# A change to a kernel

A Trainium2 kernel in raw Bass. Each change is traced through the code before it is run; then its result is given, and at the end why.

## The inputs

The reference program's inputs, by name, type and shape:

~~~text
x: float32 [4, 256, 128]
ctx_1024: float32 [4, 512, 128]
mask_1xSxS2_bk1: bool [1, 256, 512]
L0_xattn_Wq: float32 [128, 1024]
L0_xattn_bq: float32 [1024]
L0_xattn_Wk: float32 [128, 1024]
L0_xattn_bk: float32 [1024]
L0_xattn_Wv: float32 [128, 1024]
L0_xattn_bv: float32 [1024]
L0_xattn_Wo: float32 [1024, 128]
L0_xattn_bo: float32 [128]
L0_ffn_w_gate: float32 [128, 8]
L0_ffn_b_gate: float32 [8]
L0_ffn_W1: float32 [8, 128, 512]
L0_ffn_b1: float32 [8, 512]
L0_ffn_W2: float32 [8, 512, 128]
L0_ffn_b2: float32 [8, 128]
~~~

## The kernel

This version passes the check below. Parts that the changes do not touch are left out, as marked.

~~~python
from contextlib import ExitStack
import concourse.bass as bass
from concourse import mybir
from concourse.alu_op_type import AluOpType as ALU
ACT = mybir.ActivationFunctionType
AX = mybir.AxisListType
F32 = mybir.dt.float32
BF16 = mybir.dt.bfloat16
I32 = mybir.dt.int32
U8 = mybir.dt.uint8
P = 128
BANK = 512
# ... lines 13 to 16 left out
def xattn_moe(nc, x, ctx_in, mask, Wq, bq, Wk, bk, Wv, bv, Wo, bo,
              w_gate, b_gate, W1, b1, W2, b2, out):
    B, S, D = x.shape
    SK = ctx_in.shape[1]
    HD = Wq.shape[1]
    DH = 64
    H = HD // DH
    E = w_gate.shape[1]
    F = W1.shape[2]
    QT = S // P
    NT = B * QT
    N = NT * P
    FT = HD // P
    HC = F // P
    SCALE = DH ** -0.5
# ... lines 32 to 41 stand in the diff
        def sem(name):
            return stack.enter_context(nc.semaphore(name))
        banks = [stack.enter_context(nc.psum_tensor(f"bank{i}", [P, BANK], F32)) for i in range(8)]
        score_bank = [[banks[0], banks[1]], [banks[2], banks[3]]]
        turn_bank = [banks[4], banks[5]]
        work_bank = banks[6]
        out_bank = banks[7]
        x_bank = turn_bank
        q0_bank = banks[0:3]
        tail_bank = banks[3]
# ... lines 52 to 58 stand in the diff
        ctx_all = sb("ctx_all", [P, SK // P, D])
        wq_sb = sb("wq_sb", [P, HD])
# ... lines 61 to 64 left out
        NB = 3 * FT + E * HC
# ... lines 66 to 68 left out
        w1_sb = sb("w1_sb", [P, E, F])
        w2_sb = sb("w2_sb", [P, E, HC * D])
        b2_wide = sb("b2_wide", [P, E, D])
        ident = sb("ident", [P, P])
        ident_bf = sb("ident_bf", [P, P], BF16)
        ones = sb("ones", [P, P])
        ones_bf = sb("ones_bf", [P, P], BF16)
        before = sb("before", [P, P], BF16)
        minus_half = sb("minus_half", [P, NT])
# ... lines 78 to 83 stand in the diff
        stats = sb("stats", [P, NT, nc.vector.BN_STATS_DIM])
        mean_var = sb("mean_var", [P, NT, nc.vector.BN_AGGR_DIM])
        var_eps = sb("var_eps", [P, NT])
        rstd = sb("rstd", [P, NT])
# ... lines 88 to 90 left out
        bias_T = sb("bias_T", [P, NB])
# ... lines 92 to 100 left out
        zero_padded = sb("zero_padded", [P, FT * 2 * SK])
# ... lines 102 to 104 left out
        VO_BLOCKS = H * SK // P
# ... lines 106 to 115 left out
        token_rows = sb("token_rows", [P, NT, ROW])
# ... lines 117 to 124 left out
        chosen = sb("chosen", [P, QT])
        onehot = sb("onehot", [P, QT, E], BF16)
        seen = sb("seen", [P, E], BF16)
        ranks = sb("ranks", [P, QT, E])
# ... lines 129 to 145 stand in the diff
        slot_normed = flat[:, TILES * (ROW + P):TILES * (ROW + P + D)].rearrange("p (t d) -> p t d", d=D)
        plus_b2 = flat[:, TILES * (ROW + P + 2 * D):TILES * (ROW + P + 2 * D) + 2 * D].rearrange("p (t d) -> p t d", d=D)
# ... lines 148 to 155 stand in the diff
        mask_loaded, tail_loaded, biases_loaded = map(sem, ("mask_loaded", "tail_loaded", "biases_loaded"))
        wq_loaded, wk_loaded, wv_loaded, wo_loaded, bo_loaded = map(sem, ("wq_loaded", "wk_loaded", "wv_loaded", "wo_loaded", "bo_loaded"))
        router_loaded, experts_loaded = sem("router_loaded"), sem("experts_loaded")
        cleared, consts_made, more_consts = sem("cleared"), sem("consts_made"), sem("more_consts")
        var_ready, rstd_ready, normed_ready, x_bo_ready = map(sem, ("var_ready", "rstd_ready", "normed_ready", "x_bo_ready"))
        tail_filled, tail_drained = sem("tail_filled"), sem("tail_drained")
        bias_filled, bias_ready, flag_filled = sem("bias_filled"), sem("bias_ready"), sem("flag_filled")
        x_filled, x_drained, q0_filled, q0_drained = map(sem, ("x_filled", "x_drained", "q0_filled", "q0_drained"))
        far_min_ready, flag_ready, zeros_ready = sem("far_min_ready"), sem("flag_ready"), sem("zeros_ready")
        dve_done = sem("dve_done")
        x1_ready = sem("x1_ready")
        var2_ready, rstd2_ready, h_ready = sem("var2_ready"), sem("rstd2_ready"), sem("h_ready")
        normed2_filled, normed2_drained, logits_filled, logits_drained, ranks_filled, ranks_drained = map(
            sem, ("normed2_filled", "normed2_drained", "logits_filled", "logits_drained", "ranks_filled", "ranks_drained"))
# ... lines 170 to 177 stand in the diff
        tokens_ready = sem("tokens_ready")
        def semaphores(name):
            return {signal: sem(f"{name}_{signal}") for signal in (
                "ctx_loaded", "mask_ready", "filled", "drained", "odd_drained", "scored", "max_ready",
                "exp_done", "inv_ready", "normalised", "turn_filled", "turn_drained", "out_filled", "centered", "wide_normalised", "dve_done")}
# ... lines 183 to 191 left out
        def steps(W):
# ... lines 193 to 202 left out
            for b in range(B):
# ... lines 204 to 211 left out
                for j in range(QT):
                    for g in range(groups(W)):
# ... lines 214 to 220 left out
                        if W != SK and b == 0 and j == 0:
                            yield from rotating([("q", 1, 2)])
                            yield "inverse", now, 0
# ... lines 224 to 229 stand in the diff
                        if spread:
                            yield "center", now
                        if g == 0 and j == 1 and b >= 1:
                            yield "normalise", b - 1
# ... lines 234 to 239 stand in the diff
                        yield ("wide_normalise" if spread else "inverse"), now, 1
                        if g == 0 and j == 1 and b >= 1:
# ... lines 242 to 259 left out
                if b == B - 1:
                    yield "last_turn", held, 0
# ... lines 262 to 279 stand in the diff
                    yield "turn", held, 0
                    yield "turn", held, 1
# ... lines 282 to 285 left out
        def work_until(W, stage):
            count = 0
# ... lines 288 to 293 left out
        def _(sp):
# ... lines 295 to 312 left out
            sp.dma_start(w2_sb[:].rearrange("p e (c d) -> p e c d", d=D),
                         W2.rearrange("e (c p) d -> p e c d", p=P)).then_inc(experts_loaded, 16)
            sp.dma_start(b2_wide[:], b2.partition_broadcast(P)).then_inc(experts_loaded, 16)
            sp.wait_ge(flag_ready, 1)
            flag = sp.value_load(short_flag[0:1, 0:1], min_val=0, max_val=1)
            with sp.If(flag == 0):
                for b in range(B):
# ... lines 320 to 331 stand in the diff
            pool.memset(ones[:], 1.0).then_inc(consts_made, 1)
            pool.memset(minus_half[:], -0.5).then_inc(consts_made, 1)
            pool.wait_ge(cleared, 1)
            pool.affine_select(out=ident[:], in_=ident[:], compare_op=ALU.not_equal, fill=1.0, base=0,
                               pattern=[[-1, P]], channel_multiplier=1).then_inc(consts_made, 1)
            pool.memset(zero_padded[:, 0:FT * SK], 0.0).then_inc(zeros_ready, 1)
# ... lines 338 to 343 left out
            pool.memset(zero_padded[:, FT * SK + DVE_ZEROS:2 * FT * SK], 0.0).then_inc(zeros_ready, 1)
            pool.memset(empty_row[:], 0.0).then_inc(cleared, 1)
            pool.memset(ones_bf[:], 1.0).then_inc(more_consts, 1)
            pool.wait_ge(cleared, 2)
            pool.memset(empty_row[:, :, INDEX], float(N)).then_inc(more_consts, 1)
            pool.iota(falling[:], [[0, QT], [-1, E]], base=E, channel_multiplier=0,
# ... lines 350 to 355 stand in the diff
                      allow_small_or_imprecise_dtypes=True).then_inc(more_consts, 1)
            pool.iota(token_rows[:, :, INDEX].rearrange("p (b j) -> p b j", j=QT), [[S, B], [1, QT]], base=0,
                      channel_multiplier=QT, allow_small_or_imprecise_dtypes=True).then_inc(more_consts, 1)
            pool.memset(seen[:], 0.0).then_inc(more_consts, 1)
            pool.wait_ge(more_consts, 1)
# ... lines 361 to 373 left out
            def scatter_rows(k):
                if k == 0:
                    pool.wait_ge(regions_cleared, 32)
# ... lines 377 to 383 stand in the diff
                    hidden_keys = mask_u8[:, j, SK - W:SK].unsqueeze(1).to_broadcast([P, HB, W])
                    last = pool.tensor_scalar(mask_bias[:, j, :].rearrange("p (h w) -> p h w", w=W),
                                              hidden_keys, MASKED, None, ALU.mult)
# ... lines 387 to 399 left out
            flag = pool.value_load(short_flag[0:1, 0:1], min_val=0, max_val=1)
            with pool.If(flag == 1):
                attention(TAIL, short)
            with pool.Else():
# ... lines 404 to 427 stand in the diff
        def _(act):
            act.dma_start(wq_sb[:], Wq).then_inc(wq_loaded, 16)
            act.dma_start(bias_rows[0:FT, :], bq.rearrange("(m p) -> m p", p=P)).then_inc(biases_loaded, 16)
            act.dma_start(bias_rows[FT:2 * FT, :], bk.rearrange("(m p) -> m p", p=P)).then_inc(biases_loaded, 16)
            act.dma_start(bias_rows[2 * FT:3 * FT, :], bv.rearrange("(m p) -> m p", p=P)).then_inc(biases_loaded, 16)
            act.dma_start(bias_rows[3 * FT:NB, :], b1.rearrange("e (c p) -> (e c) p", p=P)).then_inc(biases_loaded, 16)
            act.dma_start(bo_wide[:], bo.partition_broadcast(P).unsqueeze(1)).then_inc(bo_loaded, 16)
            for i in range(2):
                act.wait_ge(x_filled, i + 1)
                act.activation(normed_T[:, i * BANK:(i + 1) * BANK], x_bank[i][:], ACT.Copy).then_inc(x_drained, 1)
            def gate_sums(k):
                act.wait_ge(gate_max_ready, k + 1)
                for j in range(len(ROUTED[k])):
# ... lines 441 to 446 stand in the diff
                def exponentials(n, r):
# ... lines 448 to 450 left out
                    for i in range(HB):
                        c = slice(i * W, (i + 1) * W)
                        last = act.activation(probs[:, n % 2, r, c], score_bank[n % 2][r][:, c], ACT.Exp,
                                              bias=neg_max[:, n % 2, r, i:i + 1],
# ... lines 455 to 469 left out
                for kind, at, *rest in steps(W):
# ... lines 471 to 482 left out
                    elif kind == "last_turn":
                        turns += 1
                        act.wait_ge(signals["turn_filled"], turns)
# ... lines 486 to 517 stand in the diff
        def _(pe):
            def queries(bank, b, m0):
                for m in range(m0, m0 + 2):
# ... lines 521 to 532 stand in the diff
            last.then_inc(x_filled, 1)
            pe.wait_ge(biases_loaded, 64)
            pe.transpose(work_bank[:, 0:NB], bias_rows[:], ident[0:NB, 0:NB]).then_inc(bias_filled, 1)
# ... lines 536 to 558 left out
            def gate_logits(k):
# ... lines 560 to 562 left out
                for j in range(len(ROUTED[k])):
                    last = pe.matmul(work_bank[:, j * E:(j + 1) * E], normed2_T[:, j * P:(j + 1) * P], wg_sb[:],
                                     start=True, stop=True)
# ... lines 566 to 572 stand in the diff
                for j in range(len(ROUTED[k])):
                    ranked = ranks_bank(k)[:, j * E:(j + 1) * E]
                    pe.matmul(ranked, before[:], onehot[:, j, :], start=True, stop=False)
                    for i in range(j):
# ... lines 577 to 582 stand in the diff
                count = turns = odd = 0
                free_when = {}
                count_at = {}
                def claim(bank, *reads):
                    for signal, value in free_when.get(id(bank), ()):
                        pe.wait_ge(signal, value)
                    free_when[id(bank)] = reads
# ... lines 590 to 666 left out
                def output(b, j, g, r):
# ... lines 668 to 672 left out
                    base = 0 if W == SK else (b % 2) * 8
# ... lines 674 to 680 left out
                for kind, at, *rest in steps(W):
                    if kind == "work":
                        work(at, rest[0])
                    elif kind == "score":
                        score(*at)
# ... lines 686 to 692 stand in the diff
                        claim(normed2_bank(at), (normed2_drained, at + 1))
                        transpose_rows(at)
                    elif kind == "logits":
                        claim(work_bank, (logits_drained, at + 1))
# ... lines 697 to 704 left out
            with pe.Else():
                attention(SK, full)
# ... lines 707 to 740 stand in the diff
                    hidden_tile(i)
                    result_tile(i - 1)
                    from_tile(i + 1)
# ... lines 744 to 754 stand in the diff
        @block.vector
        def _(dve):
            def chained(signal):
                links = 0
                def after(instruction):
                    nonlocal links
                    links += 1
                    instruction.then_inc(signal, 1)
                    dve.wait_ge(signal, links)
                return after
            after = chained(dve_done)
            dve.memset(zero_padded[:, FT * SK:FT * SK + DVE_ZEROS], 0.0).then_inc(zeros_ready, 1)
            x_flat = x_tok[:].rearrange("p b j d -> p (b j) d")
            def statistics_half(i):
                tiles = range(i * NT // 2, (i + 1) * NT // 2)
# ... lines 770 to 834 left out
            def wide(column, n):
                return column[:, 0:n].unsqueeze(2).to_broadcast([P, n, E])
# ... lines 837 to 843 stand in the diff
                                  bg_wide[:].to_broadcast([P, n, E]), ALU.add).then_inc(logits_drained, 1)
                dve.wait_ge(logits_drained, k + 1)
                after(dve.tensor_reduce(gate_max[:, 0:n], logits[:, 0:n, :], AX.X, ALU.max))
# ... lines 847 to 853 left out
            def place(k, after):
# ... lines 855 to 862 left out
                dve.scalar_tensor_tensor(out=row_of[:, t:t + n], in0=chosen[:, 0:n], scalar=float(N), in1=rank[:, 0:n],
                                         op0=ALU.mult, op1=ALU.add).then_inc(rows_ready, 1)
                if k == len(ROUTED) - 1:
                    return
# ... lines 867 to 872 stand in the diff
                count = 0
                after = chained(signals["dve_done"])
                def work(stage, bank):
# ... lines 876 to 905 left out
                for kind, at, *rest in steps(W):
# ... lines 907 to 918 left out
                        dve.tensor_copy(probs_T[:, rest[0], :], turn_bank[rest[0]][:]).then_inc(signals["turn_drained"], 1)
# ... lines 920 to 952 left out
                    elif kind == "h_T":
                        drain_normed(at)
                    elif kind == "logits":
# ... lines 956 to 961 stand in the diff
                attention(TAIL, short)
# ... lines 963 to 991 stand in the diff
                return e
            def finish_tile(i, e):
                dve.wait_ge(y_filled, i + 1)
# ... lines 995 to 1008 stand in the diff
                    next_e = prepare_after(i)
                    finish_tile(i - 1, before_e)
# ... lines 1011 to 1024 stand in the diff
_INS = ["x", "ctx_1024", "mask_1xSxS2_bk1", "L0_xattn_Wq", "L0_xattn_bq", "L0_xattn_Wk", "L0_xattn_bk",
# ... lines 1026 to 1038 left out
    shape = arrays["in_x"].shape
# ... lines 1040 to 1043 left out
~~~

## The check

Each version is built for the chip and then run in the instruction-level simulator with its race detector on. The run must end, and the outputs must be finite and agree with the reference within bounds. A version can fail by a data race, a semaphore race, a deadlock, NaN or inf, wrong values, a read of memory that it has not written, or a refusal by the build. The simulator fills memory that was never written with NaN and refuses most reads of bytes that still belong to an earlier tile.

## Change 1, to the kernel above

~~~diff
--- before.py
+++ after.py
@@ -32,10 +32,13 @@
     MEAN, RSTD, PROB, INDEX = D, D + 1, D + 2, D + 3
     ROW = D + 4
     TILES = NT + E - 1
+    EARLY_BATCHES = B - 2
+    EARLY = 3
+    ALL = EARLY + TILES
     ROUTED = [[QT * b + j for j in range(QT)] for b in range(B - 1)] + [[QT * (B - 1) + j] for j in range(QT)]
     SPARE = TILES - NT
     DVE_ZEROS = FT * SK * 5 // 8
-    assert D == P and FT * 2 == H and QT == 2 and F == BANK and SPARE * P <= N
+    assert EARLY <= EARLY_BATCHES * QT <= NT - EARLY and D == P and FT * 2 == H and QT == 2 and F == BANK and SPARE * P <= N
     with ExitStack() as stack:
         def sb(name, shape, dt=F32):
             return stack.enter_context(nc.sbuf_tensor(name, shape, dt))
@@ -52,7 +55,7 @@
         def normed2_bank(k):
             return work_bank if k < B - 1 else banks[1]
         def ranks_bank(k):
-            return work_bank if k < B - 1 else turn_bank[0]
+            return work_bank if k < B - 1 else banks[3]
         x_tok = sb("x_tok", [P, B, QT, D])
         mask_u8 = sb("mask_u8", [P, QT, SK], U8)
         ctx_tail = sb("ctx_tail", [P, 2, D])
@@ -78,6 +81,7 @@
         falling = sb("falling", [P, QT, E])
         thresholds = sb("thresholds", [1, E, E])
         upto = sb("upto", [1, E, E])
+        full_at = sb("full_at", [1, E, E])
         tile_index = sb("tile_index", [1, TILES, E])
         tile_row = sb("tile_row", [1, TILES])
         empty_row = sb("empty_row", [P, 1, ROW])
@@ -129,17 +133,28 @@
         rank = sb("rank", [P, QT])
         row_of = sb("row_of", [P, NT], I32)
         pairs = sb("pairs", [1, E, E])
-        tiles_of = sb("tiles_of", [1, E])
+        early_counts = sb("early_counts", [1, E])
+        full_of = sb("full_of", [1, E])
+        end_full = sb("end_full", [1, E])
+        start_full = sb("start_full", [1, E])
+        start_early = sb("start_early", [1, E])
+        end_early = sb("end_early", [1, E])
+        early_of = sb("early_of", [1, E + 1])
+        early_step = sb("early_step", [1, E])
+        late_tile_row = sb("late_tile_row", [1, TILES])
+        all_of = sb("all_of", [1, E])
+        late_of = sb("late_of", [1, E])
+        late_less_step = sb("late_less_step", [1, E])
         end_of = sb("end_of", [1, E])
         passed = sb("passed", [1, TILES, E])
         passed_tiles = sb("passed_tiles", [1, TILES, E])
         expert_f = sb("expert_f", [1, TILES])
         first_f = sb("first_f", [1, TILES])
         row_f = sb("row_f", [1, TILES])
-        expert_of = sb("expert_of", [1, TILES], I32)
-        first_row = sb("first_row", [1, TILES], I32)
+        expert_of = sb("expert_of", [1, ALL], I32)
+        first_row = sb("first_row", [1, ALL], I32)
         used_tiles = sb("used_tiles", [1, 1], I32)
-        assert VO_BLOCKS * D >= TILES * (ROW + P + 2 * D) + 2 * D and FT * 2 * SK >= 5 * F
+        assert VO_BLOCKS * D >= TILES * (ROW + P + 2 * D) + 2 * D and FT * 2 * SK >= 5 * F + EARLY * D
         flat = vo[:].rearrange("p t d -> p (t d)")
         tile_rows = flat[:, 0:TILES * ROW].rearrange("p (t d) -> p t d", d=ROW)
         rows_T = flat[:, TILES * ROW:TILES * (ROW + P)]
@@ -148,8 +163,20 @@
         results = flat[:, TILES * (ROW + P + D):TILES * (ROW + P + 2 * D)].rearrange("p (t d) -> p t d", d=D)
         w1_stage = zero_padded[:, 0:3 * F].rearrange("p (i f) -> p i f", i=3)
         hidden = zero_padded[:, 3 * F:5 * F].rearrange("p (i f) -> p i f", i=2)
+        results_early = zero_padded[:, 5 * F:5 * F + EARLY * D].rearrange("p (t d) -> p t d", d=D)
         b1_stage = sb("b1_stage", [P, 3, HC])
-        token_of = sb("token_of", [P, TILES], I32)
+        token_of = sb("token_of", [P, ALL], I32)
+        tile_rows_early = sb("tile_rows_early", [P, EARLY, ROW])
+        slot_normed_early = sb("slot_normed_early", [P, EARLY, D])
+        rows_T_early = sb("rows_T_early", [P, EARLY * P])
+        def rows_at(i, columns):
+            return tile_rows_early[:, i, columns] if i < EARLY else tile_rows[:, i - EARLY, columns]
+        def slot_normed_at(i):
+            return slot_normed_early[:, i, :] if i < EARLY else slot_normed[:, i - EARLY, :]
+        def rows_T_at(i):
+            return rows_T_early[:, i * P:(i + 1) * P] if i < EARLY else rows_T[:, (i - EARLY) * P:(i - EARLY + 1) * P]
+        def results_at(i):
+            return results_early[:, i, :] if i < EARLY else results[:, i - EARLY, :]
         out_rows = out.rearrange("b s d -> (b s) d")
         regions = nc.dram_tensor("regions", [(E + 1) * N, ROW], F32).ap()
         x_loaded = [sem("x_loaded0"), sem("x_loaded1")]
@@ -170,8 +197,11 @@
         gate_max_ready, gate_sum_ready = sem("gate_max_ready"), sem("gate_sum_ready")
         counts_filled = sem("counts_filled")
         onehot_ready, seen_ready, rows_ready, table_ready = map(sem, ("onehot_ready", "seen_ready", "rows_ready", "table_ready"))
-        regions_cleared, scattered = sem("regions_cleared"), sem("scattered")
-        tile_loaded = [sem(f"tile_loaded{i}") for i in range(TILES)]
+        regions_cleared, scattered_early, scattered = sem("regions_cleared"), sem("scattered_early"), sem("scattered")
+        early_counts_filled, early_table_ready, early_staged = map(
+            sem, ("early_counts_filled", "early_table_ready", "early_staged"))
+        early_counts_ready = sem("early_counts_ready")
+        tile_loaded = [sem(f"tile_loaded{i}") for i in range(ALL)]
         slot_ready, turned, turn_drained = sem("slot_ready"), sem("turned"), sem("turn_drained")
         staged, hid_filled, relu_done = sem("staged"), sem("hid_filled"), sem("relu_done")
         y_filled, plus_ready, result_ready, result_scattered = map(sem, ("y_filled", "plus_ready", "result_ready", "result_scattered"))
@@ -224,6 +254,8 @@
                             yield "inverse", now, 1
                             held = now
                             continue
+                        if g == 0 and j == 0 and b == B - 1:
+                            yield "early_counts", b
                         if held:
                             yield "turn", held, 0
                             yield "turn", held, 1
@@ -234,6 +266,8 @@
                         if room:
                             yield "work", room.pop(0), work_bank
                         yield "inverse", now, 0
+                        if g == 0 and j == 0 and b == B - 1:
+                            yield "early_table", b
                         if held:
                             yield "out", held, 0
                             yield "out", held, 1
@@ -262,18 +296,27 @@
                     yield "last_turn", held, 1
                     yield "logits", b - 1
                     yield "out", held, 0
+                    yield "early_slots", 0
+                    yield "early_slots", 1
                     yield "out", held, 1
+                    yield "early_turn", 0
+                    yield "early_stage", 0
                     yield "normalise", b
                     yield "ln2", B
                     yield "h_T", b
                     yield "rank", b - 1
+                    yield "early_hidden", 0
                     yield "normalise", B
                     yield "logits", b
+                    yield "early_turn", 1
+                    yield "early_stage", 1
                     yield "h_T", B
                     yield "rank", b
                     yield "scatter", b - 1
                     yield "scatter", b
                     yield "logits", B
+                    yield "early_slots", 2
+                    yield "early_result", 0
                     yield "rank", B
                     yield "scatter", B
                 elif W == SK:
@@ -320,12 +363,18 @@
                     if b:
                         sp.wait_ge(full["drained"], work_until(SK, ("ctx", b - 1)))
                     sp.dma_start(ctx_all[:], ctx_in[b].rearrange("(t p) d -> p t d", p=P)).then_inc(full["ctx_loaded"], 16)
+            sp.wait_ge(early_table_ready, 1)
+            sp.wait_ge(scattered_early, 16 * EARLY_BATCHES * QT)
+            for i in range(EARLY):
+                row = sp.value_load(first_row[0:1, i:i + 1], min_val=0, max_val=(E + 1) * N - P)
+                sp.dma_start(rows_at(i, slice(0, ROW)), regions[bass.ds(row, P), :]).then_inc(tile_loaded[i], 16)
             sp.wait_ge(table_ready, 1)
-            rows = [sp.value_load(first_row[0:1, i:i + 1], min_val=0, max_val=(E + 1) * N - P) for i in range(2)]
-            sp.wait_ge(scattered, 16 * NT)
-            for i in range(TILES):
-                row = rows[i] if i < 2 else sp.value_load(first_row[0:1, i:i + 1], min_val=0, max_val=(E + 1) * N - P)
-                sp.dma_start(tile_rows[:, i, :], regions[bass.ds(row, P), :]).then_inc(tile_loaded[i], 16)
+            rows = [sp.value_load(first_row[0:1, i:i + 1], min_val=0, max_val=(E + 1) * N - P) for i in (EARLY, EARLY + 1)]
+            sp.wait_ge(scattered, 16 * (NT - EARLY_BATCHES * QT))
+            for i in range(EARLY, ALL):
+                row = rows[i - EARLY] if i < EARLY + 2 else sp.value_load(first_row[0:1, i:i + 1], min_val=0,
+                                                                          max_val=(E + 1) * N - P)
+                sp.dma_start(rows_at(i, slice(0, ROW)), regions[bass.ds(row, P), :]).then_inc(tile_loaded[i], 16)
         @block.gpsimd
         def _(pool):
             pool.memset(ident[:], 0.0).then_inc(cleared, 1)
@@ -350,6 +399,9 @@
                       allow_small_or_imprecise_dtypes=True).then_inc(more_consts, 1)
             pool.iota(thresholds[:], [[0, E], [P, E]], base=0, channel_multiplier=0,
                       allow_small_or_imprecise_dtypes=True).then_inc(more_consts, 1)
+            pool.iota(full_at[:], [[0, E], [P, E]], base=P, channel_multiplier=0,
+                      allow_small_or_imprecise_dtypes=True).then_inc(more_consts, 1)
+            pool.memset(early_of[:], 0.0).then_inc(more_consts, 1)
             pool.iota(tile_index[:], [[1, TILES], [0, E]], base=0, channel_multiplier=0,
                       allow_small_or_imprecise_dtypes=True).then_inc(more_consts, 1)
             pool.iota(tile_row[:], [[P, TILES]], base=E * N, channel_multiplier=0,
@@ -377,7 +429,8 @@
                 pool.wait_ge(rows_ready, k + 1)
                 for t in ROUTED[k]:
                     pool.indirect_dma_start(out=regions, out_offset=bass.IndirectOffsetOnAxis(ap=row_of[:, t:t + 1], axis=0),
-                                            in_=token_rows[:, t, :], in_offset=None).then_inc(scattered, 16)
+                                            in_=token_rows[:, t, :], in_offset=None).then_inc(
+                                                scattered_early if k < EARLY_BATCHES else scattered, 16)
             def attention(W, signals):
                 HB = heads_a_bank(W)
                 for j in range(QT):
@@ -404,24 +457,26 @@
                 attention(SK, full)
             def scatter_result(i):
                 pool.wait_ge(tile_loaded[i], 16)
-                pool.tensor_copy(token_of[:, i:i + 1], tile_rows[:, i, INDEX:INDEX + 1]).then_inc(tokens_ready, 1)
+                pool.tensor_copy(token_of[:, i:i + 1], rows_at(i, slice(INDEX, INDEX + 1))).then_inc(tokens_ready, 1)
                 pool.wait_ge(tokens_ready, i + 1)
                 pool.wait_ge(result_ready, i + 1)
                 pool.indirect_dma_start(out=out_rows, out_offset=bass.IndirectOffsetOnAxis(ap=token_of[:, i:i + 1], axis=0),
-                                        in_=results[:, i, :], in_offset=None, bounds_check=N - 1,
+                                        in_=results_at(i), in_offset=None, bounds_check=N - 1,
                                         oob_is_err=False).then_inc(result_scattered, 16)
             def scatter_from(i):
-                if i == TILES:
-                    pool.wait_ge(result_scattered, 16 * TILES)
+                if i == ALL:
+                    pool.wait_ge(result_scattered, 16 * ALL)
                     return
                 with pool.If(used > i):
                     scatter_result(i)
                     scatter_from(i + 1)
                 with pool.Else():
                     pool.wait_ge(result_scattered, 16 * i)
+            for i in range(EARLY):
+                scatter_result(i)
             pool.wait_ge(table_ready, 1)
-            used = pool.value_load(used_tiles[0:1, 0:1], min_val=NT, max_val=TILES)
-            for i in range(NT):
+            used = pool.value_load(used_tiles[0:1, 0:1], min_val=NT, max_val=ALL)
+            for i in range(EARLY, NT):
                 scatter_result(i)
             scatter_from(NT)
         @block.scalar
@@ -441,6 +496,28 @@
                     last = act.activation(exps[:, j, :], logits[:, j, :], ACT.Exp, bias=gate_neg_max[:, j:j + 1],
                                           accum_out=gate_sum[:, j:j + 1])
                 last.then_inc(gate_sum_ready, 1)
+            def turned_rows(i):
+                act.wait_ge(turned, i + 1)
+                act.activation(rows_T_at(i), banks[4 + i % 2][:, 0:P], ACT.Copy).then_inc(turn_drained, 1)
+            def relu(i):
+                act.wait_ge(hid_filled, i + 1)
+                if i >= 2:
+                    act.wait_ge(y_filled, i - 1)
+                for c in range(HC):
+                    act.activation(hidden[:, i % 2, c * P:(c + 1) * P], banks[i % 2][:, c * P:(c + 1) * P], ACT.Relu,
+                                   bias=b1_stage[:, i % 3, c:c + 1]).then_inc(relu_done, 1)
+            def relu_tile(i):
+                if i + 1 < ALL:
+                    turned_rows(i + 1)
+                relu(i)
+            def stage_early(i):
+                act.wait_ge(early_table_ready, 1)
+                act.wait_ge(experts_loaded, 48)
+                act.wait_ge(x1_ready, NT)
+                e = act.value_load(expert_of[0:1, i:i + 1], min_val=0, max_val=E - 1)
+                act.activation(b1_stage[:, i, :].unsqueeze(1),
+                               bias_T[:, 3 * FT:NB].rearrange("p (e c) -> p e c", c=HC)[:, bass.ds(e, 1), :], ACT.Copy)
+                act.activation(w1_stage[:, i, :].unsqueeze(1), w1_sb[:, bass.ds(e, 1), :], ACT.Copy).then_inc(early_staged, 1)
             def attention(W, signals):
                 HB = heads_a_bank(W)
                 width = SK if W == SK else B * W
@@ -486,32 +563,28 @@
                         act.activation(probs_T[:, rest[0], :], turn_bank[rest[0]][:], ACT.Copy).then_inc(signals["turn_drained"], 1)
                     elif kind == "logits":
                         gate_sums(at)
+                    elif kind == "early_turn":
+                        turned_rows(at)
+                    elif kind == "early_stage":
+                        stage_early(at)
+                    elif kind == "early_hidden":
+                        relu(at)
             act.wait_ge(flag_ready, 1)
             flag = act.value_load(short_flag[0:1, 0:1], min_val=0, max_val=1)
             with act.If(flag == 1):
                 attention(TAIL, short)
             with act.Else():
                 attention(SK, full)
-            def turned_rows(i):
-                act.wait_ge(turned, i + 1)
-                act.activation(rows_T[:, i * P:(i + 1) * P], banks[4 + i % 2][:, 0:P], ACT.Copy).then_inc(turn_drained, 1)
-            def relu(i):
-                act.wait_ge(hid_filled, i + 1)
-                if i >= 2:
-                    act.wait_ge(y_filled, i - 1)
-                for c in range(HC):
-                    act.activation(hidden[:, i % 2, c * P:(c + 1) * P], banks[i % 2][:, c * P:(c + 1) * P], ACT.Relu,
-                                   bias=b1_stage[:, i % 3, c:c + 1]).then_inc(relu_done, 1)
-            def relu_tile(i):
-                if i + 1 < TILES:
-                    turned_rows(i + 1)
-                relu(i)
+            stage_early(2)
+            turned_rows(2)
+            relu(1)
+            relu(2)
+            turned_rows(EARLY)
             act.wait_ge(table_ready, 1)
-            used = act.value_load(used_tiles[0:1, 0:1], min_val=NT, max_val=TILES)
-            turned_rows(0)
-            for i in range(NT):
+            used = act.value_load(used_tiles[0:1, 0:1], min_val=NT, max_val=ALL)
+            for i in range(EARLY, NT):
                 relu_tile(i)
-            for i in range(NT, TILES):
+            for i in range(NT, ALL):
                 with act.If(used > i):
                     relu_tile(i)
         @block.tensor
@@ -521,12 +594,12 @@
                     last = pe.matmul(bank[:, (m - m0) * S:(m - m0 + 1) * S], wq_sb[:, m * P:(m + 1) * P],
                                      normed_T[:, b * S:(b + 1) * S], start=True, stop=True)
                 return last
-            def warm_up(products):
+            def warm_up(bank, products):
                 for _ in range(products):
-                    last = pe.matmul(banks[0][:, 0:P], ones[:], ones[:], start=True, stop=True)
+                    last = pe.matmul(bank[:, 0:P], ones[:], ones[:], start=True, stop=True)
                 return last
             pe.wait_ge(consts_made, 3)
-            warm_up(12)
+            warm_up(banks[0], 12)
             pe.wait_ge(normed_ready, 1)
             for t in range(4):
                 last = pe.transpose(x_bank[0][:, t * P:(t + 1) * P], normed[:, t, :], ident[:])
@@ -566,7 +639,7 @@
                 last.then_inc(logits_filled, 1)
             def expert_ranks(k):
                 if k == 0:
-                    pe.wait_ge(more_consts, 10)
+                    pe.wait_ge(more_consts, 12)
                 pe.wait_ge(onehot_ready, k + 1)
                 if k:
                     pe.wait_ge(seen_ready, k)
@@ -577,6 +650,36 @@
                         pe.matmul(ranked, ones_bf[:], onehot[:, i, :], start=False, stop=False)
                     last = pe.matmul(ranked, ones_bf[:], seen[:], start=False, stop=True)
                 last.then_inc(ranks_filled, 1)
+            def turn_rows(i):
+                if i >= 2:
+                    pe.wait_ge(turn_drained, i - 1)
+                pe.wait_ge(slot_ready, i + 1)
+                pe.transpose(banks[4 + i % 2][:, 0:P], slot_normed_at(i), ident[:]).then_inc(turned, 1)
+            def hidden_tile(i):
+                if EARLY <= i < ALL - 1:
+                    turn_rows(i + 1)
+                pe.wait_ge(turn_drained, i + 1)
+                if i < EARLY:
+                    pe.wait_ge(early_staged, i + 1)
+                else:
+                    pe.wait_ge(staged, i - EARLY + 1)
+                if i >= 2:
+                    pe.wait_ge(relu_done, HC * (i - 1))
+                for c in range(HC):
+                    last = pe.matmul(banks[i % 2][:, c * P:(c + 1) * P], w1_stage[:, i % 3, c * P:(c + 1) * P],
+                                     rows_T_at(i), start=True, stop=True)
+                last.then_inc(hid_filled, 1)
+            def result_tile(i):
+                e = pe.value_load(expert_of[0:1, i:i + 1], min_val=0, max_val=E - 1)
+                if i >= 2:
+                    pe.wait_ge(plus_ready, i - 1)
+                if i == 1:
+                    pe.wait_ge(ranks_drained, B + 1)
+                for c in range(HC):
+                    pe.wait_ge(relu_done, HC * i + c + 1)
+                    last = pe.matmul(banks[2 + i % 2][:, 0:D].unsqueeze(1), hidden[:, i % 2, c * P:(c + 1) * P],
+                                     w2_sb[:, bass.ds(e, 1), c * D:(c + 1) * D], start=(c == 0), stop=(c == HC - 1))
+                last.then_inc(y_filled, 1)
             def attention(W, signals):
                 HB = heads_a_bank(W)
                 width = SK if W == SK else B * W
@@ -686,7 +789,21 @@
                     elif kind in ("turn", "last_turn"):
                         turn(*at, rest[0])
                     elif kind == "warm_up":
-                        warm_up(at)
+                        warm_up(banks[0], at)
+                    elif kind == "early_counts":
+                        claim(work_bank, (early_counts_ready, 1))
+                        pe.wait_ge(onehot_ready, EARLY_BATCHES)
+                        pe.wait_ge(seen_ready, EARLY_BATCHES - 1)
+                        for i in range(QT):
+                            pe.matmul(work_bank[0:1, 0:E], ones_bf[:, 0:1], onehot[:, i, :], start=(i == 0), stop=False)
+                        pe.matmul(work_bank[0:1, 0:E], ones_bf[:, 0:1], seen[:], start=False,
+                                  stop=True).then_inc(early_counts_filled, 1)
+                    elif kind == "early_turn":
+                        turn_rows(at)
+                    elif kind == "early_hidden":
+                        hidden_tile(at)
+                    elif kind == "early_result":
+                        result_tile(at)
                     elif kind == "out":
                         output(*at, rest[0])
                     elif kind == "h_T":
@@ -707,34 +824,15 @@
             pe.wait_ge(logits_drained, B + 1)
             pe.matmul(work_bank[0:1, 0:E], ones_bf[:, 0:1], seen[:], start=True, stop=False)
             pe.matmul(work_bank[0:1, 0:E], ones_bf[:, 0:1], onehot[:, 0, :], start=False, stop=True).then_inc(counts_filled, 1)
-            warm_up(18)
-            def turn_rows(i):
-                if i >= 2:
-                    pe.wait_ge(turn_drained, i - 1)
-                pe.wait_ge(slot_ready, i + 1)
-                pe.transpose(banks[4 + i % 2][:, 0:P], slot_normed[:, i, :], ident[:]).then_inc(turned, 1)
-            def hidden_tile(i):
-                if i + 1 < TILES:
-                    turn_rows(i + 1)
-                pe.wait_ge(turn_drained, i + 1)
-                pe.wait_ge(staged, i + 1)
-                if i >= 2:
-                    pe.wait_ge(relu_done, HC * (i - 1))
-                for c in range(HC):
-                    last = pe.matmul(banks[i % 2][:, c * P:(c + 1) * P], w1_stage[:, i % 3, c * P:(c + 1) * P],
-                                     rows_T[:, i * P:(i + 1) * P], start=True, stop=True)
-                last.then_inc(hid_filled, 1)
-            def result_tile(i):
-                e = pe.value_load(expert_of[0:1, i:i + 1], min_val=0, max_val=E - 1)
-                if i >= 2:
-                    pe.wait_ge(plus_ready, i - 1)
-                for c in range(HC):
-                    pe.wait_ge(relu_done, HC * i + c + 1)
-                    last = pe.matmul(banks[2 + i % 2][:, 0:D].unsqueeze(1), hidden[:, i % 2, c * P:(c + 1) * P],
-                                     w2_sb[:, bass.ds(e, 1), c * D:(c + 1) * D], start=(c == 0), stop=(c == HC - 1))
-                last.then_inc(y_filled, 1)
+            turn_rows(2)
+            hidden_tile(1)
+            hidden_tile(2)
+            result_tile(1)
+            result_tile(2)
+            pe.wait_ge(x1_ready, NT)
+            warm_up(out_bank, 8)
             def from_tile(i):
-                if i == TILES:
+                if i == ALL:
                     result_tile(i - 1)
                     return
                 with pe.If(used > i):
@@ -744,11 +842,10 @@
                 with pe.Else():
                     result_tile(i - 1)
             pe.wait_ge(table_ready, 1)
-            pe.wait_ge(experts_loaded, 48)
-            used = pe.value_load(used_tiles[0:1, 0:1], min_val=NT, max_val=TILES)
-            turn_rows(0)
-            hidden_tile(0)
-            for i in range(1, NT):
+            used = pe.value_load(used_tiles[0:1, 0:1], min_val=NT, max_val=ALL)
+            turn_rows(EARLY)
+            hidden_tile(EARLY)
+            for i in range(EARLY + 1, NT):
                 hidden_tile(i)
                 result_tile(i - 1)
             from_tile(NT)
@@ -837,7 +934,7 @@
             def choose(k, after):
                 n = len(ROUTED[k])
                 if k == 0:
-                    dve.wait_ge(more_consts, 10)
+                    dve.wait_ge(more_consts, 12)
                     dve.wait_ge(router_loaded, 32)
                 dve.wait_ge(logits_filled, k + 1)
                 dve.tensor_tensor(logits[:, 0:n, :], work_bank[:, 0:n * E].rearrange("p (j e) -> p j e", e=E),
@@ -867,6 +964,41 @@
                 for j in range(n - 1):
                     after(dve.tensor_tensor(seen[:], seen[:], onehot[:, j, :], ALU.add))
                 dve.tensor_tensor(seen[:], seen[:], onehot[:, n - 1, :], ALU.add).then_inc(seen_ready, 1)
+            def normalise_slots(i):
+                dve.wait_ge(tile_loaded[i], 16)
+                dve.tensor_scalar(slot_normed_at(i), rows_at(i, slice(0, D)), rows_at(i, slice(MEAN, MEAN + 1)),
+                                  rows_at(i, slice(RSTD, RSTD + 1)), ALU.subtract, ALU.mult).then_inc(slot_ready, 1)
+            def tile_table(tiles, count, end, weight, row, after):
+                shape = [1, count, E]
+                after(dve.tensor_tensor(passed[:, 0:count, :], tile_index[:, 0:count, :],
+                                              end.unsqueeze(1).to_broadcast(shape), ALU.is_ge))
+                after(dve.tensor_tensor(passed_tiles[:, 0:count, :], passed[:, 0:count, :],
+                                              weight.unsqueeze(1).to_broadcast(shape), ALU.mult))
+                dve.tensor_reduce(expert_f[:, 0:count], passed[:, 0:count, :], AX.X, ALU.add)
+                after(dve.tensor_reduce(first_f[:, 0:count], passed_tiles[:, 0:count, :], AX.X, ALU.add))
+                dve.tensor_scalar(expert_of[:, tiles], expert_f[:, 0:count], float(E - 1), None, ALU.min)
+                after(dve.scalar_tensor_tensor(out=row_f[:, 0:count], in0=expert_f[:, 0:count], scalar=-float(N),
+                                                     in1=row, op0=ALU.mult, op1=ALU.add))
+                return dve.scalar_tensor_tensor(out=first_row[:, tiles], in0=first_f[:, 0:count], scalar=-float(P),
+                                                in1=row_f[:, 0:count], op0=ALU.mult, op1=ALU.add)
+            def sum_pairs(out, of, after):
+                after(dve.tensor_tensor(pairs[:], of.unsqueeze(1).to_broadcast([1, E, E]), upto[:], ALU.mult))
+                after(dve.tensor_reduce(out, pairs[:], AX.X, ALU.add))
+            def early_table(after):
+                dve.wait_ge(early_counts_ready, 1)
+                after(dve.tensor_tensor(pairs[:], early_counts[:].unsqueeze(2).to_broadcast([1, E, E]), full_at[:],
+                                              ALU.is_ge))
+                after(dve.tensor_reduce(full_of[:], pairs[:], AX.X, ALU.add))
+                sum_pairs(end_full[:], full_of[:], after)
+                dve.tensor_scalar(end_early[:], end_full[:], float(EARLY), None, ALU.min)
+                after(dve.tensor_tensor(start_full[:], end_full[:], full_of[:], ALU.subtract))
+                after(dve.tensor_scalar(start_early[:], start_full[:], float(EARLY), None, ALU.min))
+                after(dve.tensor_tensor(early_of[:, 0:E], end_early[:], start_early[:], ALU.subtract))
+                tile_table(slice(0, EARLY), EARLY, end_early[:], early_of[:, 0:E], tile_row[:, 0:EARLY],
+                           after).then_inc(early_table_ready, 1)
+                dve.tensor_tensor(early_step[:], early_of[:, 1:E + 1], early_of[:, 0:E], ALU.subtract)
+                after(dve.scalar_tensor_tensor(out=late_tile_row[:], in0=early_of[:, 0:1].to_broadcast([1, TILES]),
+                                                     scalar=float(P), in1=tile_row[:], op0=ALU.mult, op1=ALU.add))
             def attention(W, signals):
                 HB = heads_a_bank(W)
                 width = SK if W == SK else B * W
@@ -956,6 +1088,13 @@
                         choose(at, after)
                     elif kind == "rank":
                         place(at, after)
+                    elif kind == "early_counts":
+                        dve.wait_ge(early_counts_filled, 1)
+                        dve.tensor_copy(early_counts[:], work_bank[0:1, 0:E]).then_inc(early_counts_ready, 1)
+                    elif kind == "early_table":
+                        early_table(after)
+                    elif kind == "early_slots":
+                        normalise_slots(at)
             dve.wait_ge(flag_ready, 1)
             flag = dve.value_load(short_flag[0:1, 0:1], min_val=0, max_val=1)
             with dve.If(flag == 1):
@@ -963,29 +1102,19 @@
             with dve.Else():
                 attention(SK, full)
             dve.wait_ge(counts_filled, 1)
-            after(dve.tensor_tensor(pairs[:], work_bank[0:1, 0:E].unsqueeze(2).to_broadcast([1, E, E]), thresholds[:], ALU.is_gt))
-            after(dve.tensor_reduce(tiles_of[:], pairs[:], AX.X, ALU.add))
-            after(dve.tensor_tensor(pairs[:], tiles_of[:].unsqueeze(1).to_broadcast([1, E, E]), upto[:], ALU.mult))
-            after(dve.tensor_reduce(end_of[:], pairs[:], AX.X, ALU.add))
-            after(dve.tensor_tensor(passed[:], tile_index[:], end_of[:].unsqueeze(1).to_broadcast([1, TILES, E]), ALU.is_ge))
-            dve.tensor_copy(used_tiles[:], end_of[:, E - 1:E])
-            after(dve.tensor_tensor(passed_tiles[:], passed[:], tiles_of[:].unsqueeze(1).to_broadcast([1, TILES, E]), ALU.mult))
-            dve.tensor_reduce(expert_f[:], passed[:], AX.X, ALU.add)
-            after(dve.tensor_reduce(first_f[:], passed_tiles[:], AX.X, ALU.add))
-            after(dve.scalar_tensor_tensor(out=row_f[:], in0=expert_f[:], scalar=-float(N), in1=tile_row[:], op0=ALU.mult, op1=ALU.add))
-            dve.tensor_scalar(expert_of[:], expert_f[:], float(E - 1), None, ALU.min)
-            dve.scalar_tensor_tensor(out=first_row[:], in0=first_f[:], scalar=-float(P), in1=row_f[:], op0=ALU.mult,
-                                     op1=ALU.add).then_inc(table_ready, 1)
+            after(dve.tensor_tensor(pairs[:], work_bank[0:1, 0:E].unsqueeze(2).to_broadcast([1, E, E]), thresholds[:],
+                                          ALU.is_gt))
+            after(dve.tensor_reduce(all_of[:], pairs[:], AX.X, ALU.add))
+            after(dve.tensor_tensor(late_of[:], all_of[:], early_of[:, 0:E], ALU.subtract))
+            dve.tensor_tensor(late_less_step[:], late_of[:], early_step[:], ALU.subtract)
+            sum_pairs(end_of[:], late_of[:], after)
+            dve.tensor_scalar(used_tiles[:], end_of[:, E - 1:E], float(EARLY), None, ALU.add)
+            tile_table(slice(EARLY, ALL), TILES, end_of[:], late_less_step[:], late_tile_row[:], after).then_inc(table_ready, 1)
             dve.wait_ge(table_ready, 1)
             dve.wait_ge(experts_loaded, 48)
-            def normalise_slots(i):
-                dve.wait_ge(tile_loaded[i], 16)
-                dve.tensor_scalar(slot_normed[:, i, :], tile_rows[:, i, 0:D], tile_rows[:, i, MEAN:MEAN + 1],
-                                  tile_rows[:, i, RSTD:RSTD + 1], ALU.subtract, ALU.mult).then_inc(slot_ready, 1)
             def stage_weights(i):
                 e = dve.value_load(expert_of[0:1, i:i + 1], min_val=0, max_val=E - 1)
-                if i >= 3:
-                    dve.wait_ge(relu_done, HC * (i - 2))
+                dve.wait_ge(relu_done, HC * (i - 2))
                 dve.tensor_copy(b1_stage[:, i % 3, :].unsqueeze(1),
                                 bias_T[:, 3 * FT:NB].rearrange("p (e c) -> p e c", c=HC)[:, bass.ds(e, 1), :])
                 dve.tensor_copy(w1_stage[:, i % 3, :].unsqueeze(1), w1_sb[:, bass.ds(e, 1), :]).then_inc(staged, 1)
@@ -995,14 +1124,14 @@
                 dve.tensor_tensor(plus_b2[:, i % 2, :].unsqueeze(1), banks[2 + i % 2][:, 0:D].unsqueeze(1),
                                   b2_wide[:, bass.ds(e, 1), :], ALU.add).then_inc(plus_ready, 1)
                 dve.wait_ge(plus_ready, i + 1)
-                dve.scalar_tensor_tensor(out=results[:, i, :], in0=plus_b2[:, i % 2, :], scalar=tile_rows[:, i, PROB:PROB + 1],
-                                         in1=tile_rows[:, i, 0:D], op0=ALU.mult, op1=ALU.add).then_inc(result_ready, 1)
+                dve.scalar_tensor_tensor(out=results_at(i), in0=plus_b2[:, i % 2, :], scalar=rows_at(i, slice(PROB, PROB + 1)),
+                                         in1=rows_at(i, slice(0, D)), op0=ALU.mult, op1=ALU.add).then_inc(result_ready, 1)
             def prepare_after(i):
-                if i + 2 < TILES:
+                if i + 2 < ALL:
                     normalise_slots(i + 2)
-                return stage_weights(i + 1) if i + 1 < TILES else None
+                return stage_weights(i + 1) if i + 1 < ALL else None
             def from_tile(i, before_e, e):
-                if i == TILES:
+                if i == ALL:
                     finish_tile(i - 1, before_e)
                     return
                 with dve.If(used > i):
@@ -1011,14 +1140,17 @@
                     from_tile(i + 1, e, next_e)
                 with dve.Else():
                     finish_tile(i - 1, before_e)
-            used = dve.value_load(used_tiles[0:1, 0:1], min_val=NT, max_val=TILES)
-            before_e = None
-            e = stage_weights(0)
-            normalise_slots(0)
-            normalise_slots(1)
-            for i in range(NT):
+            used = dve.value_load(used_tiles[0:1, 0:1], min_val=NT, max_val=ALL)
+            early_e = [dve.value_load(expert_of[0:1, i:i + 1], min_val=0, max_val=E - 1) for i in range(EARLY)]
+            for i in range(EARLY - 1):
+                finish_tile(i, early_e[i])
+            before_e, e = early_e[-1], stage_weights(EARLY)
+            finish_tile(EARLY - 1, before_e)
+            normalise_slots(EARLY)
+            normalise_slots(EARLY + 1)
+            for i in range(EARLY, NT):
                 next_e = prepare_after(i)
-                if i:
+                if i > EARLY:
                     finish_tile(i - 1, before_e)
                 before_e, e = e, next_e
             from_tile(NT, before_e, e)
~~~

### Trace

1. Diff in order.
- Constants `EARLY_BATCHES = B - 2`, `EARLY = 3`, `ALL = EARLY + TILES`.
- `ranks_bank(k >= B-1)` moves from `banks[4]` to `banks[3]`.
- New small `[1, ...]` tables; `expert_of`, `first_row`, `token_of` grow to `ALL`. New early row, normed and turned buffers; `results_early` in `zero_padded`.
- New semaphores `scattered_early`, `early_counts_filled`, `early_counts_ready`, `early_table_ready`, `early_staged`, plus three `tile_loaded`.
- New steps `early_counts`, `early_table`, `early_slots`, `early_turn`, `early_stage`, `early_hidden`, `early_result`.
- SP loads three tiles early. Pool gains two constants and splits the scatter semaphore.
- ACT, PE and DVE move their expert-tile helpers up. The late table uses counts less early tiles.

2. Constants. QT=2, so NT=2B; the assert needs 3 <= 2B-4 <= 2B-3, which holds for B >= 4. `more_consts` waits go from 10 to 12; exactly two increments are added (`full_at`, `early_of`).

3. Scatter totals. k < B-2 gives 2(B-2) DMAs on `scattered_early`; SP waits `16 * EARLY_BATCHES * QT`. The rest are k=B-2 (two tiles), B-1 and B (one each), four in all; SP waits 16*(NT-2(B-2)) = 64. Both waits ask the full sum, so no partial count passes, as the Trainium skill's DMA page requires.

4. Early counts. PE waits `onehot_ready >= B-2` and `seen_ready >= B-3`, so `seen` should hold batches up to B-4 and `onehot` batch B-3. Can `place(B-3)` change `seen` underneath? DVE waits `early_counts_filled` at its own `early_counts` step, so a later `rank` step is ordered behind the matmuls. The position of `logits B-3` and `rank B-3` is in left-out lines; the tail's logits-then-rank split is consistent with rank b-2 falling in batch b. `claim(work_bank, (early_counts_ready, 1))` guards the next writer.

5. Early table arithmetic. `full_at[e][m] = P(m+1)`, so `is_ge` counts full tiles. Suppose full_of = [2,0,2]: end_full [2,2,4], end_early [2,2,3], start_early [0,2,2], early_of [2,0,1]. Tile 2: passed = 2, first = 2, row = E*N + 2P - 2N - 2P = (E-2)N, the first row of expert 2. Correct. If fewer than three are full, passed = E and the row falls in region 0, the empty rows; the row limits hold.

6. Late table. `late_less_step[e] = late_of[e] - early_of[e+1] + early_of[e]`. Summed over passed experts below e this is start_late - early_of[e] + early_of[0]. With `late_tile_row = tile_row + P*early_of[0]`, the row is (E-e)N + P*(t - start_late + early_of[e]). Correct. For e = E the extra column `early_of[E]` is read, filled by the Pool memset that the `more_consts` wait covers. `used = EARLY + late` lies in [NT, ALL].

7. DVE chains. Unchained `end_early`, `early_step`, `expert_f` are each followed by a chained instruction before their reader; DVE is strict FIFO per the Trainium skill's PSUM page, and a chained wait follows in each case. The early `expert_of` write precedes the `early_table_ready` increment and the later `after`, so `early_e` reads finished bytes; the late table writes columns from 3 on only.

8. DRAM. Does the early load race the scatters of k >= B-2? Early tiles cover rows below P*full_of of an expert, already counted; later tokens rank at or above the count, or the tile is in region 0. Bytes are disjoint. Late unused tiles reach up to SPARE+3 tiles from the start of region 0; the lines that clear `regions` are left out, so how far is cleared cannot be read.

9. PSUM. Early turn 0 uses `banks[4]` and 1 uses `banks[5]`. Both follow `out held 1`, which needs `probs_T` copied out of those banks. Hidden 0 in `banks[0]` and result 0 in `banks[2]` have no `claim`; their last readers are maxima and exponentials, which precede the normalised probabilities that `last_turn` needs. Ranks B-1 and B move to `banks[3]`; `result_tile(1)` waits `ranks_drained >= B+1`. Hidden 1 in `banks[1]` follows `logits_drained >= B+1`, hence the drained transpose. Moving ranks off `banks[4]` removes a clash with turn 2.

10. Deadlock in the tail. ACT `early_stage 0` waits `x1_ready >= NT`. DVE reaches `normalise B` through `h_T b` and `rank b-1`; PE issues both before `early_hidden 0`, the first PE step that needs `early_staged`. ACT's `gate_sums(B-2)` precedes the stage too. No cycle. That `x1_ready` climbs to NT rests on left-out lines.

11. After attention. PE: turn 2 (`turn_drained` 1, `slot_ready` 3), hidden 1, hidden 2 (`relu_done` HC), result 1, result 2 (`plus_ready` 1). ACT: stage 2, turn 2, relu 1, relu 2 (`y_filled` 1 from early_result 0). DVE: finish 0 and 1, then `stage_weights(3)` waits `relu_done` HC, finish 2, slots 3 and 4. PE turn 3 needs `slot_ready` 4, which depends on results 0 to 2 and on `tile_loaded[3]`, not on turn 3. Middle tile 4: `staged` 2, `turn_drained` 5, `relu_done` 3HC; all reachable. Last tile ALL-1: no further turn on PE, and `relu_tile` skips it likewise.

12. Overlays. ACT writes `w1_stage` over `zero_padded` during the tail; scores are finished by the exponentials, and `x1_ready >= NT` adds the outputs. `results_early` starts at 5F, beyond `hidden`, and the assert bounds it. `plus_b2` over `vo` is written after `counts_filled`, behind the outputs in PE order.

13. `warm_up(out_bank, 8)` follows `x1_ready >= NT`, so the residual add has read `banks[7]`. Pool copies touch SBUF only; ACT's dynamic-slice copies are SBUF to SBUF. New SBUF is about 5 KiB; the total cannot be formed.

14. Forecast: no fault is established. The riskiest new access is ACT's `w1_stage` write over `zero_padded` inside attention, closed by `act.wait_ge(x1_ready, NT)`. Remaining doubt is in the unseen step placement and the extent of the cleared region. A pass is expected.

Verdict before the run: it passes the check (chance of passing: 70 in 100).

### Result

The version failed with a semaphore race.

~~~text
SemaphoreRace: The program ends on core 0 but no engine of the core is ordered after these semaphore increments. Wait for each on core 0 before the program ends (a plain Pool drain also waits for Pool's own DMAs):
  semaphore $171 tile_loaded15: SP (I-316) (incremented it to 16)
  semaphore $172 tile_loaded16: SP (I-330) (incremented it to 16)
  semaphore $173 tile_loaded17: SP (I-344) (incremented it to 16)
~~~

## Trying a fix

The message says that SP's loads counted by `tile_loaded15` to `tile_loaded17` reach 16, but nothing is ordered after them when the program ends. SP loads every tile up to `ALL - 1`. Beyond the fixed tiles, DVE's `normalise_slots(i + 2)` runs only under `used > i`, so it waits up to tile `used + 1`; Pool's `scatter_result` stops at `used - 1`. Index 14 being the last one waited for points to `used` = 13 and `ALL` = 18. With `TILES` = 15, that same reach covered the old last index 14; `ALL = EARLY + TILES` adds three loads beyond it. A repair can supply a wait for every late load whatever `used` is. The end of SP's program is outside every branch and holds up no other engine's work.

~~~diff
--- before.py
+++ after.py
@@ -376,4 +376,6 @@
                                                                           max_val=(E + 1) * N - P)
                 sp.dma_start(rows_at(i, slice(0, ROW)), regions[bass.ds(row, P), :]).then_inc(tile_loaded[i], 16)
+            for i in range(EARLY, ALL):
+                sp.wait_ge(tile_loaded[i], 16)
         @block.gpsimd
         def _(pool):
~~~

Each `tile_loaded` semaphore gets one increment of 16, so SP's waits are reachable and order its end after every late load for any `used`; the three early loads already have unconditional waits in DVE and Pool. No new semaphore or memory is needed, and SP issues nothing afterwards that could close a cycle. The remaining risk is a value fault hidden behind this report, such as the unseen extent of the cleared region. A pass is likely. Chance of passing: 88 in 100.

The patched version passed the check.

The pass confirms that the three reported increments now have an engine ordered after them; the patched version was not run on a chip. The patch cures the fault and gives up no printed overlap, since SP issues nothing later. Its waits below `NT` are redundant: Pool's `for i in range(EARLY, NT):` already makes them. Another place is the `Else` branch of Pool's `scatter_from`, with waits for the tiles from `i` to `ALL - 1`; its end at `i == ALL` needs none, since `scatter_result` has then waited for every load.

## Why change 1 failed

Before the change, DVE's two-tile lookahead alone reached the last load, so that protection already depended on the input.

The three loads fill slots that no output uses. Whether a load still in flight at the end harms a chip or a later kernel is not settled; it was not run.

The trace in hindsight. No step checked that every load's semaphore has a wait before the end of the program. Step 1 noted "three `tile_loaded`", and step 8 saw that there are "Late unused tiles", but asked only which DRAM rows they read. Step 11 traced "Last tile ALL-1: no further turn on PE, and `relu_tile` skips it likewise", which holds when that tile runs, but did not ask who waits for its load when `used` is smaller.

The printed code showed it: SP's loop has no condition, and Pool's `scatter_from` ends in `pool.Else()` with only `pool.wait_ge(result_scattered, 16 * i)`. Step 6 had the range of `used` as [NT, ALL]; any value below ALL - 2 leaves loads unwaited.

Steps 2, 3, 5 and 6 hold. Step 14 put the remaining doubt in the unseen step placement and the cleared region, and its forecast of a pass was wrong. Step 8's open point, the cleared extent, did not cause this failure, and the patched version passed.

To carry over. When a change adds unconditional DMA loads whose consumers run only under a runtime tile count, take the smallest count and check that some engine still waits for each load's semaphore before the program ends. A fixed lookahead that covered the old number of loads may miss the added ones.
